# A change to a kernel

A Trainium2 kernel in raw Bass. Each change is traced through the code before it is run; then its result is given, and at the end why.

## The inputs

From the reference program:

~~~python
kernel_name = 'mk_seq_preln_d1_jaxref_r8_37d413'
~~~

The reference program's inputs, by name, type and shape:

~~~text
L0_attn_x: float32 [16, 256, 128]
L0_attn_W_in: float32 [128, 256]
L0_attn_b_in: float32 [256]
L0_attn_W_gate: float32 [128, 256]
L0_attn_b_gate: float32 [256]
L0_attn_conv_w: float32 [256, 1, 4]
L0_attn_conv_b: float32 [256]
L0_attn_A_log: float32 [256, 16]
L0_attn_D_skip: float32 [256]
L0_attn_W_delta: float32 [256, 256]
L0_attn_b_delta: float32 [256]
L0_attn_W_B: float32 [256, 16]
L0_attn_W_C: float32 [256, 16]
L0_attn_W_out: float32 [256, 128]
L0_attn_b_out: float32 [128]
L0_ffn_Wqkv: float32 [6, 128, 3072]
L0_ffn_q_scale: float32 [6, 64]
L0_ffn_k_scale: float32 [6, 64]
L0_ffn_Wo: float32 [6, 1024, 128]
L0_ffn_ln_g: float32 [6, 128]
L0_ffn_ln_b: float32 [6, 128]
L0_ffn_W1: float32 [6, 128, 682]
L0_ffn_b1: float32 [6, 682]
L0_ffn_W2: float32 [6, 341, 128]
L0_ffn_b2: float32 [6, 128]
~~~

## The kernel

This version passes the check below. Parts that the changes do not touch are left out, as marked.

~~~python
import concourse.bass as bass
from concourse import mybir
from contextlib import ExitStack
BATCH, SEQ, DIM = 16, 256, 128
TOKENS = BATCH * SEQ
P = 128
GROUP = 512
GROUPS = TOKENS // GROUP
SEQ_PER_GROUP = GROUP // SEQ
CHUNKS = SEQ // P
D_INNER, D_STATE, CONV = 256, 16, 4
MT = D_INNER // P
DEPTH, HEADS, HEAD, WINDOW = 6, 16, 64, 32
INNER = HEADS * HEAD
HALF = HEAD // 2
PAIRS = HEADS // 2
HID = int(DIM * 4 * 2 / 3)
HT = [(m * P, min(P, HID - m * P)) for m in range((HID + P - 1) // P)]
NHT = len(HT)
NLN = 4
SPAN = 2 * WINDOW
STEPS = 2
STEP_PAIRS = PAIRS // STEPS
STEP_HEADS = 2 * STEP_PAIRS
UNITS = 4
STEP_COLS = INNER // STEPS
V_BUF = 4
TS_BUF = 4
LAYER = BATCH * UNITS
# ... lines 30 to 32 left out
LAG_STAGE, LAG_MEAN, LAG_VAR, LAG_NORMED = 17, 19, 21, 22
# ... lines 34 to 36 left out
def layer_slots(e, body):
    for k in range(TURN):
        body(0, k)
    with e.Fori(0, DEPTH - 1) as l:
        for k in range(TURN, TURN + LAYER):
            body(l, k)
    for k in range(TURN, max(FINAL) + 1):
        body(DEPTH - 1, k)
# ... lines 45 to 71 left out
def build(nc, t, out):
# ... lines 73 to 75 left out
    with ctx:
# ... lines 77 to 83 left out
        def item(e, s, n):
            e.wait_ge(s[0], n + (1 + s[1]))
        def slot(e, s, n):
            e.wait_ge(s[0], n + 1)
# ... lines 88 to 90 left out
        ds = bass.ds
        x1T = sb("x1T", [P, TOKENS])
        xT = sb("xT", [P, TOKENS])
# ... lines 94 to 96 left out
        meanw = sb("meanw", [P, P])
        mask = sb("mask", [P, 2 * SPAN], bf16)
        base_q = sb("base_q", [P, CHUNKS, 2, HEAD])
        base_k = sb("base_k", [P, CHUNKS, 2, HEAD])
        tab_q = sb("tab_q", [P, CHUNKS, 2, HEAD])
        tab_k = sb("tab_k", [P, CHUNKS, 2, HEAD])
        scale_q = sb("scale_q", [P, DEPTH, HEAD])
        scale_k = sb("scale_k", [P, DEPTH, HEAD])
# ... lines 105 to 112 left out
        xs = [sb(f"xs{u}", [P, SEQ]) for u in range(2)]
# ... lines 114 to 123 left out
        arena = sb("arena", [P, ARENA])
        at = [0]
        def cut(cols):
            a = arena[:, at[0]:at[0] + cols]
            at[0] += cols
            assert at[0] <= ARENA, at[0]
            return a
        kT = [cut(PAIRS * (WINDOW + SEQ)).rearrange("p (a t) -> p a t", a=PAIRS) for _ in range(2)]
        vs = [cut(CHUNKS * STEP_COLS).rearrange("p (c n) -> p c n", c=CHUNKS) for _ in range(V_BUF)]
        prob = [cut(2 * STEP_HEADS * SPAN).rearrange("p (h t) -> p h t", t=SPAN) for _ in range(2)]
        ts = [cut(INNER).rearrange("p (h e) -> p h e", h=HEADS) for _ in range(TS_BUF)]
        ffn_at = at[0]
        xc, sq2, rstd = ([cut(GROUP)] for _ in range(3))
        attention_at = at[0]
        qT = [cut(PAIRS * SEQ).rearrange("p (a t) -> p a t", a=PAIRS) for _ in range(2)]
        vn = [cut(CHUNKS * STEP_COLS).rearrange("p (c n) -> p c n", c=CHUNKS) for _ in range(V_BUF)]
        probT = cut(STEP_HEADS * P).rearrange("p (h a t) -> p h a t", h=2, a=STEP_PAIRS)
        oT = cut(STEP_PAIRS * SEQ).rearrange("p (a t) -> p a t", a=STEP_PAIRS)
        sq = [cut(INNER) for _ in range(2)]
        tu = cut(2 * INNER).rearrange("p (s h e) -> p s h e", s=2, h=HEADS)
# ... lines 144 to 146 left out
        for buffers in (xc, sq2, rstd):
            buffers += [cut(GROUP) for _ in range(NLN - 1)]
        xtok = [tu.rearrange("p s h e -> p (s h e)")[:, GROUP * u:GROUP * u + GROUP].rearrange("p (c f) -> p c f", f=DIM) for u in range(2)]
        fin = [sq[0][:, GROUP * u:GROUP * u + GROUP] for u in range(2)]
        at[0] = 0
# ... lines 152 to 165 stand in the diff
        at[0] = ffn_at
        cacc, zabs, zexp, zpos, delta, dx, gated = ([cut(GROUP) for _ in range(MT)] for _ in range(7))
        zlog = zexp
        dbx = [cut(GROUP) for _ in range(NH_BUF)]
        hst = [cut(GROUP) for _ in range(NHC)]
        c_sb = [x.rearrange("p s t -> p (s t)")[:, 0:GROUP] for x in xz]
        PAD = SEQ + CONV - 1
        xz_of = [xz, [arena[:, ffn_at + 14 * GROUP + m * SEQ_PER_GROUP * PAD:ffn_at + 14 * GROUP + (m + 1) * SEQ_PER_GROUP * PAD]
                      .rearrange("p (s t) -> p s t", s=SEQ_PER_GROUP) for m in range(MT)]]
        cacc_of = [cacc, hst[0:MT]]
        hc = cacc + [cut(GROUP) for _ in range(NHC - MT)]
        r1 = cut(GROUP)
        r2 = cut(GROUP)
        bc_parts = cut(GROUP // 2).bitcast(bf16)
# ... lines 180 to 185 stand in the diff
        TRB = ctx.enter_context(nc.psum_tensor("trb", [P, 512], f32))
        SC = ctx.enter_context(nc.psum_tensor("sc", [P, 2 * 512], f32))
        OB = ctx.enter_context(nc.psum_tensor("ob", [P, 2 * 512], f32))
        bank = [QK[:, 0:512], QK[:, 512:1024], VOB[:, :], TRB[:, :], SC[:, 0:512], SC[:, 512:1024], OB[:, 0:512], OB[:, 512:1024]]
        dA = [bank[2][:, :], bank[3][:, :]]
        const_in = sem("const_in")
        lpar_in = sem("lpar_in")
# ... lines 193 to 235 left out
        y_step = sem("y_step", NHC)
# ... lines 237 to 239 left out
        mo_used = sem("mo_used", 1)
        p_mean = sem("p_mean")
        p_xc = sem("p_xc")
        p_sq = sem("p_sq")
        p_var = sem("p_var")
        p_log = sem("p_log", 1)
        p_rstd = sem("p_rstd")
        p_out = sem("p_out", 1)
# ... lines 248 to 251 left out
        tabs_done = sem("tabs_done")
        lpar_done = sem("lpar_done")
        xs_ready = sem("xs_ready")
# ... lines 255 to 260 left out
        roped = sem("roped", 2)
# ... lines 262 to 265 left out
        vproj_done = sem("vproj_done", 2 * UNITS)
# ... lines 267 to 286 left out
        y_done = sem("y_done", 1)
        x_next = sem("x_next", GROUPS)
        f_sum = sem("f_sum")
        f_turned = sem("f_turned", 2)
        f_ready = sem("f_ready", 2)
# ... lines 292 to 297 stand in the diff
        SKIP = {5: 0, 7: 1}
        BC = {10: 0, 11: 1}
        Z_ABS, Z_POS, Z_EXP, Z_LOG = range(4)
        PIECES = {5: ((Z_ABS, 0),), 9: ((Z_POS, 0), (Z_EXP, 0)), 11: ((Z_LOG, 0), (Z_ABS, 1)), 13: ((Z_POS, 1), (Z_EXP, 1))}
        SQUARE_AT, ROOT_AT = 5, 7
        PAIR = 2 * MT - 1
        PRODUCTS = D_STATE // 2 * PAIR + 1
        KEPT = D_STATE // 2 - 1
        def products(n):
            return n // 2 * PAIR + (PAIR if n % 2 else MT) + (1 if n == D_STATE - 1 else 0)
# ... lines 308 to 312 left out
        def group_loop(e, first, last, body):
            with e.Fori(first, last) as i:
# ... lines 315 to 319 left out
        def _(sp):
# ... lines 321 to 349 left out
            with nc.allow_non_contiguous_dma("small parameters, once"):
                for dst, src in vectors:
                    sp.dma_start(dst, src.rearrange("l p -> p l")).then_inc(lpar_in[0], 16)
                for dst, src in ((scale_q, t["L0_ffn_q_scale"]), (scale_k, t["L0_ffn_k_scale"])):
                    sp.dma_start(dst[:], src.unsqueeze(0).to_broadcast([P, DEPTH, HEAD])).then_inc(lpar_in[0], 16)
            def load_qkv(l, n):
                cols = slice(n * INNER, n * INNER + INNER)
                sp.dma_start(wqkv[:, cols], t["L0_ffn_Wqkv"][ds(l, 1), :, cols].rearrange("o p n -> p (o n)")).then_inc(wqkv_in[n][0], 16)
            def load_wo(l):
                sp.dma_start(wo[:], t["L0_ffn_Wo"][ds(l, 1), :, :].rearrange("o (a p) n -> p (o a) n", p=P)).then_inc(wo_in[0], 16)
            def load_w1(l):
                sp.dma_start(w1[:], t["L0_ffn_W1"][ds(l, 1), :, :].rearrange("o p n -> p (o n)")).then_inc(w1_in[0], 16)
            def load_w2(l):
# ... lines 363 to 365 left out
                sp.dma_start(w2[0:hn, NHT - 1:NHT, :], t["L0_ffn_W2"][ds(l, 1), h0:HID, :].rearrange("o p n -> p o n")).then_inc(w2_in[0], 16)
# ... lines 367 to 409 left out
        N_LPAR = 16 * (3 + 2 * NHT + 2)
        @block.gpsimd
        def _(pool):
# ... lines 413 to 417 left out
            for u in range(2):
                nc.gpsimd.memset(hid_last[u][:], 0.0)
                nc.gpsimd.memset(xs[u][:, 0:1], 0.0)
            nc.gpsimd.memset(xs2[:, :, 0:1], 0.0)
            for m in range(MT):
                nc.gpsimd.memset(xz_of[1][m][:, :, 0:CONV - 1], 0.0)
                last = nc.gpsimd.memset(xz[m][:, :, 0:CONV - 1], 0.0)
            last.then_inc(cleared[0], 1)
            def scan_group(g):
                for n in range(D_STATE):
                    if n % 2 and n < D_STATE - 1:
# ... lines 429 to 431 left out
                        item(pool, scan_done, g * (D_STATE * MT) + (k - NH_BUF)) if k >= NH_BUF else None
                        nc.gpsimd.tensor_tensor(dbx[k % NH_BUF], dx[MT - 1], b_sb, ALU.mult).then_inc(dbx_pool[0], 1)
                    item(pool, c_kept, g * D_STATE + n)
                    for m in range(MT):
                        k = n * MT + m
                        item(pool, scan_done, g * (D_STATE * MT) + k)
                        slot(pool, y_step, g * (D_STATE * MT) + k)
# ... lines 439 to 445 stand in the diff
                last = nc.gpsimd.memset(vs[n][0:WINDOW, 0, :], 0.0)
            last.then_inc(cleared[0], 1)
            def add_halves(U, B, u, c, j):
                slot(pool, tr_done, U * 2 + 1)
                for h in range(2):
# ... lines 451 to 453 left out
            def scale(U, B, u, c, j):
                item(pool, summed, U * 2 + 1)
                pool.wait_ge(r_done[0], U + 1)
                for h in range(2):
                    part = ts[c * 2 + j][:, 8 * h:8 * h + 8, :]
                    nc.gpsimd.tensor_tensor(part, part, rnorm[j][:, 8 * h:8 * h + 8].unsqueeze(2).to_broadcast([P, 8, HEAD]), ALU.mult) \
                        .then_inc(scaled[0], 1)
            def normalise(s, B, u, j, n):
                pool.wait_ge(rinv_ready[0], s + 1)
                for h in range(2):
                    part = prob[n % 2][:, STEP_HEADS * h:STEP_HEADS * h + STEP_HEADS, :]
                    nc.gpsimd.tensor_tensor(part, part, rinv[n % 2][:, STEP_HEADS * h:STEP_HEADS * h + STEP_HEADS].unsqueeze(2)
                                            .to_broadcast([P, STEP_HEADS, SPAN]), ALU.mult).then_inc(normed[0], 1)
# ... lines 467 to 476 left out
        def _(act_e):
            A = nc.scalar.activation
# ... lines 479 to 481 left out
            def norms_of(g0):
                for u in range(NLN):
                    item(act_e, ln_xc, g0 + u)
                    A(sq2[u], xc[u], ACT.Square).then_inc(ln_sq[0], 1)
                for u in range(NLN):
                    item(act_e, ln_var, g0 + u)
                    slot(act_e, ln_out, g0 + u)
                    A(rstd[u], bank[NLN + u][:], ACT.Ln, bias=eps[:, 0:1]).then_inc(ln_log[0], 1)
                    item(act_e, ln_log, g0 + u)
                    A(rstd[u], rstd[u], ACT.Exp, scale=-0.5).then_inc(ln_rstd[0], 1)
            group_loop(act_e, 0, GROUPS // NLN, lambda i: norms_of(i * NLN))
            def open_conv(g, u, first=False):
                for m in range(MT):
                    item(act_e, in_done, g * (2 * MT) + m)
                    slot(act_e, conv_done, g * MT + m)
                    A(xz_of[u][m][:, :, CONV - 1:], bank[m].rearrange("p (s t) -> p s t", t=SEQ), ACT.Identity,
                      bias=mpar[:, m, B_IN:B_IN + 1]).then_inc(in_used[m][0], 1)
                for m in range(MT):
# ... lines 500 to 502 left out
                    A(cacc_of[u][m].rearrange("p (s t) -> p s t", t=SEQ), xz_of[u][m][:, :, CONV - 1:], ACT.Identity,
                      scale=conv_w[:, m, CONV - 1:CONV], bias=mpar[:, m, CONV_B:CONV_B + 1]).then_inc(conv_open[0], 1)
# ... lines 505 to 508 left out
            def close_conv(g, u):
                for m in range(MT):
                    item(act_e, conv_done, g * MT + m)
                    A(act[m][:, ds(g * GROUP, GROUP)], cacc_of[u][m], ACT.Silu).then_inc(act_done[0], 1)
            act_e.wait_ge(const_in[0], N_CONST)
            A(a_neg, a_neg, ACT.Exp).then_inc(a_done[0], 1)
# ... lines 515 to 524 left out
            def prepare(g, piece, m):
                if piece == Z_ABS:
                    item(act_e, d_done, g * MT + m)
                    A(zabs[m], bank[6 + m][:], ACT.Abs, bias=mpar[:, m, B_DELTA:B_DELTA + 1]).then_inc(z_abs[0], 1)
                elif piece == Z_POS:
                    A(zpos[m], bank[6 + m][:], ACT.Relu, bias=mpar[:, m, B_DELTA:B_DELTA + 1]).then_inc(z_pos[0], 1)
                elif piece == Z_EXP:
                    item(act_e, z_abs, g * MT + m)
                    A(zexp[m], zabs[m], ACT.Exp, scale=-1.0).then_inc(z_exp[0], 1)
                else:
                    item(act_e, z_exp, g * MT + m)
                    A(zlog[m], zexp[m], ACT.Ln, bias=1.0).then_inc(z_log[0], 1)
            def split(g):
                item(act_e, bc_done, g)
                A(bc_parts, bank[6][:], ACT.Copy).then_inc(bc_step[0], 1)
                item(act_e, bc_step, g * 4 + 1)
# ... lines 541 to 552 stand in the diff
            def scan_group(g, first, last):
                def decay(n, m):
                    k = n * MT + m
                    if n == 0:
                        item(act_e, delta_done, g * MT + m)
                    act_e.wait_ge(scan_done[0], g * (D_STATE * MT) + (k + 1))
                    d3 = delta[m].rearrange("p (s t) -> p s t", t=SEQ)
                    a3 = dA[k % NDA].rearrange("p (s t) -> p s t", t=SEQ)
                    A(a3[:, :, 1:], d3[:, :, 1:], ACT.Exp, scale=a_neg[:, m, n:n + 1]).then_inc(dA_done[0], 1)
                def keep_b(n):
                    item(act_e, dbx_done, g * PRODUCTS + (products(n) - 1))
                    slot(act_e, dbx_pool, g * KEPT + n // 2)
                    A(b_sb, bank[0][:], ACT.Copy).then_inc(b_kept[0], 1)
                def keep_c(n):
                    item(act_e, c_ready, g * D_STATE + n)
                    slot(act_e, hc0_done, g * D_STATE + n)
                    slot(act_e, hc1_done, g * D_STATE + n)
                    A(c_sb[n % 2], bank[1][:], ACT.Copy).then_inc(c_kept[0], 1)
# ... lines 571 to 574 left out
                for n in range(1, D_STATE, 2):
                    decay(n, 1)
                    if n < D_STATE - 1:
                        keep_b(n)
                    keep_c(n)
                    if n + 1 < D_STATE:
                        decay(n + 1, 0)
# ... lines 582 to 587 stand in the diff
                            root_of(g + -1)
                        decay(n + 1, 1)
                        keep_c(n + 1)
                        decay(n + 2, 0)
                if not last:
                    prepare(g + 1, Z_LOG, 1)
                    split(g + 1)
            item(act_e, a_done, 1)
            for piece in (Z_ABS, Z_POS, Z_EXP, Z_LOG):
                for m in range(MT):
                    prepare(0, piece, m)
# ... lines 599 to 606 stand in the diff
                    cols = slice(512 * h, 512 * h + 512)
                    act_e.wait_ge(proj_done[0], U * 2 + h + 1)
                    A(sq[j][:, cols], QK[:, cols], ACT.Square).then_inc(sq_ready[0], 1)
            def norms(U, B, u, c, j):
                act_e.wait_ge(ssqc_ready[0], U + 1)
                A(lnv[j][:], ssqc[j][:], ACT.Ln, scale=LN_SCALE).then_inc(ln_done[0], 1)
                act_e.wait_ge(ln_done[0], U + 1)
                slot(act_e, scaled, U * 2 + 1)
                A(rnorm[j][:], lnv[j][:], ACT.Exp, scale=-0.5).then_inc(r_done[0], 1)
            def turned(U, B, u, c, j, h):
                if h == 0:
                    slot(act_e, s_done, B * STEPS + 1)
                item(act_e, tr_done, U * 2 + h)
                at_col = c * P + (WINDOW if j else 0)
                A((qT, kT)[j][u][:, 4 * h:4 * h + 4, at_col:at_col + P], TRB.rearrange("p (a t) -> p a t", a=4), ACT.Copy) \
                    .then_inc(tr_evac[0], 1)
            def v_evac(V, n, c):
                item(act_e, vproj_done, V)
                if c == 0:
                    slot(act_e, pv_done, n[0])
                A(vn[n[1] % V_BUF][:, c, :], VOB[:, :], ACT.Copy).then_inc(v_ready[0], 1)
            def exps(s, B, u, j, n):
                item(act_e, sub_done, s)
                A(prob[n % 2], prob[n % 2], ACT.Exp).then_inc(exp_done[0], 1)
            def probs_evac(s, B, u, j, n):
                for h in range(2):
                    item(act_e, pt_done, s * 2 + h)
                    A(probT[:, h], OB[:, 512 * h:512 * h + 512].rearrange("p (a t) -> p a t", a=STEP_PAIRS), ACT.Copy).then_inc(pt_evac[0], 1)
            def out_evac(s, B, u, j, n):
                item(act_e, pv_done, s)
                slot(act_e, wo_done, s)
# ... lines 638 to 649 stand in the diff
                A(xs2[0:64], x3[0:64], ACT.Copy)
                A(xs2[64:P, :, 1:SEQ], x3[64:P, :, 0:SEQ - 1], ACT.Copy).then_inc(ln_in[0], 1)
            def gelu(group, n, m, done, col):
                h0, hn = HT[m]
                act_e.wait_ge(up_done[0], n * (2 * NHT) + done + 1)
                if m == 0:
                    slot(act_e, y_done, n)
                A(gl(group, m)[0:hn], SC[0:hn, col:col + 512], ACT.Gelu, bias=lpar[0:hn, 3 + NHT + m:4 + NHT + m]).then_inc(gelu_done[0], 1)
            def layer_slot(l, k):
# ... lines 659 to 662 left out
                drain = isinstance(l, int) and l == DEPTH - 1 and k >= LAYER - PER_GROUP + LAG_UP[0]
# ... lines 664 to 674 left out
                if at_:
                    item(act_e, ln_xc, at_[1] + GROUPS)
                    A(sq2[0], xc[0], ACT.Square).then_inc(ln_sq[0], 1)
                at_ = group_at(l, k, LAG_VAR)
                if at_:
                    item(act_e, ln_var, at_[1] + GROUPS)
                    item(act_e, ln_out, at_[1] + (GROUPS - 1))
                    A(rstd[0], bank[2][:], ACT.Ln, bias=eps[:, 0:1]).then_inc(ln_log[0], 1)
                    item(act_e, ln_log, at_[1] + GROUPS)
                    A(rstd[0], rstd[0], ACT.Exp, scale=-0.5).then_inc(ln_rstd[0], 1)
# ... lines 685 to 700 left out
                if k % UNITS == 2:
                    at_ = unit_at(l, k, -2)
                    if at_:
                        stage_x(at_[1], at_[2], (k + 2) // UNITS % BATCH, l + (k + 2) // LAYER)
# ... lines 705 to 712 left out
            def with_final(l, k):
                layer_slot(l, k)
                g = final_at(l, k)
                if g is not None:
                    item(act_e, f_turned, g)
                    if g < 2:
                        item(act_e, summed, LAST_UNIT * 2 + 1)
# ... lines 720 to 729 stand in the diff
            give_credits(dve, [p_out, ln_xc, ln_out, dbx_done, scan_done, mo_used,
                               ssq_done, roped, sub_done, x_next, conv_done])
            for g in range(GROUPS):
                item(dve, x_turned, g)
                V.tensor_copy(x1T[:, g * GROUP:(g + 1) * GROUP], bank[g][:]).then_inc(x_kept[0], 1)
            def plain_norm(g0, dst):
                def body(i):
                    for u in range(NLN):
                        item(dve, ln_mean, i * NLN + (g0 + u))
                        slot(dve, ln_out, i * NLN + (g0 + u))
                        V.tensor_tensor(xc[u], x1T[:, ds((i * NLN + u) * GROUP, GROUP)], bank[u][:], ALU.subtract).then_inc(ln_xc[0], 1)
                    for u in range(NLN):
                        item(dve, ln_rstd, i * NLN + (g0 + u))
                        V.tensor_tensor(dst[:, ds((i * NLN + u) * GROUP, GROUP)], xc[u], rstd[u], ALU.mult).then_inc(ln_out[0], 1)
# ... lines 744 to 748 left out
            V.tensor_scalar(a_neg, a_neg, -1.0, None, ALU.mult).then_inc(a_done[0], 1)
            dve.wait_ge(ident_in[0], 16)
            for m in range(MT):
                V.tensor_scalar(skip[m], ident[:], mpar[:, m, D_SK:D_SK + 1], None, ALU.mult).then_inc(skip_made[0], 1)
# ... lines 753 to 766 left out
            steps = D_STATE * MT
            def inputs(g):
                cols = ds(g * GROUP, GROUP)
                item(dve, bc_step, g * 4)
                V.tensor_tensor(r1, bank[6][:], bc_parts, ALU.subtract).then_inc(bc_step[0], 1)
                for m in range(MT):
                    item(dve, z_log, g * MT + m)
                    item(dve, z_pos, g * MT + m)
                    V.tensor_tensor(delta[m], zpos[m], zlog[m], ALU.add).then_inc(delta_done[0], 1)
                item(dve, bc_step, g * 4 + 2)
                V.tensor_tensor(r2[0:32], r1[0:32], bc_parts[0:32], ALU.subtract).then_inc(bc_step[0], 1)
                for m in range(MT):
                    item(dve, delta_done, g * MT + m)
                    V.tensor_tensor(dx[m], delta[m], act[m][:, cols], ALU.mult).then_inc(dx_done[0], 1)
            def gate(g):
                cols = ds(g * GROUP, GROUP)
                slot(dve, mo_done, g)
# ... lines 784 to 789 stand in the diff
                V.scalar_tensor_tensor(out=x1T[:, cols], in0=bank[7][:], scalar=mpar[:, 0, B_OUT:B_OUT + 1], in1=x1T[:, cols],
                                       op0=ALU.add, op1=ALU.add).then_inc(mo_used[0], 1)
            def products_of(g, n, halves):
                item(dve, b_ready, g * D_STATE + n)
                for m in halves:
# ... lines 795 to 799 left out
                    V.tensor_tensor(dbx[k % NH_BUF], dx[m], bank[0][:], ALU.mult).then_inc(dbx_done[0], 1)
            def scan_of(g, n, m):
                k = n * MT + m
                item(dve, dA_done, g * steps + k)
                if n % 2 and m and n < D_STATE - 1:
                    item(dve, dbx_pool, g * KEPT + n // 2)
                else:
                    item(dve, dbx_done, g * PRODUCTS + (products(n) - (1 if n % 2 and n < D_STATE - 1 else MT - m)))
                slot(dve, (hc0_done, hc1_done)[m], g * D_STATE + n)
                V.tensor_tensor_scan(hst[k % NHC], dA[k % NDA], dbx[k % NH_BUF], 0.0, ALU.mult, ALU.add).then_inc(scan_done[0], 1)
# ... lines 810 to 819 stand in the diff
                    if n == ADD_AT and not first:
                        add_output(g + -1)
                    if n == CENTRE_AT and not first:
                        centre_output(g + -1)
                    if n % 2 == 0 and n:
# ... lines 825 to 828 left out
                    elif n % 2:
                        products_of(g, n, range(MT - 1 if n < D_STATE - 1 else MT))
                        scan_of(g, n, 0)
                    else:
                        products_of(g, n, range(MT))
                        for m in range(MT):
                            scan_of(g, n, m)
                scan_of(g, D_STATE - 1, MT - 1)
                if not last:
# ... lines 838 to 855 stand in the diff
                for h in range(2):
                    heads = slice(8 * h, 8 * h + 8)
                    src = QK[:, 512 * h:512 * h + 512].rearrange("p (h e) -> p h e", h=8)
                    dve.wait_ge(sq_ready[0], U * 2 + h + 1)
                    V.tensor_tensor(tu[:, 0, heads], src, tab[:, c, 0:1, :].to_broadcast([P, 8, HEAD]), ALU.mult)
                    V.tensor_tensor(swapped(tu[:, 1, heads]), src.rearrange("p h (s e) -> p h s e", s=2),
                                    tab[:, c, 1:2, :].rearrange("p o (s e) -> p o s e", s=2).to_broadcast([P, 8, 2, HALF]),
                                    ALU.mult).then_inc(roped[0], 1)
            def square_sums(U, B, u, c, j):
                V.tensor_reduce(ssq[j][:], sq[j].rearrange("p (h e) -> p h e", h=HEADS), op=ALU.add, axis=AX.X).then_inc(ssq_done[0], 1)
                item(dve, ssq_done, U)
                V.tensor_scalar(ssqc[j][:], ssq[j][:], NORM_FLOOR, None, ALU.max).then_inc(ssqc_ready[0], 1)
            def maxima(s, B, u, j, n):
                item(dve, s_done, s)
                scores = SC[:, :].rearrange("p (h t) -> p h t", t=SPAN)
                V.reduce_max(mx[n % 2][:], scores, AX.X).then_inc(mx_done[0], 1)
                slot(dve, pt_done, s * 2 + 1)
                dve.wait_ge(mx_done[0], s + 1)
                V.tensor_tensor(prob[n % 2], scores, mx[n % 2][:, :].unsqueeze(2).to_broadcast([P, 2 * STEP_HEADS, SPAN]), ALU.subtract) \
                    .then_inc(sub_done[0], 1)
            def sums(s, B, u, j, n):
                dve.wait_ge(exp_done[0], s + 1)
                V.tensor_reduce(rsum[n % 2][:], prob[n % 2], op=ALU.add, axis=AX.X).then_inc(sum_done[0], 1)
                dve.wait_ge(sum_done[0], s + 1)
                V.reciprocal(rinv[n % 2][:], rsum[n % 2][:]).then_inc(rinv_ready[0], 1)
            def add_x(s, B, u, j, n, col):
# ... lines 882 to 885 left out
                V.tensor_tensor(xT[:, cols], VOB[:, 0:SEQ], xT[:, cols], ALU.add).then_inc(x_added[0], 1)
            def hidden(group, n, m, done, col):
# ... lines 888 to 890 left out
                V.scalar_tensor_tensor(out=gl(group, m)[0:hn], in0=SC[0:hn, col:col + 512], scalar=lpar[0:hn, 3 + m:4 + m], in1=gl(group, m)[0:hn],
                                       op0=ALU.add, op1=ALU.mult).then_inc(hid_done[0], 1)
            def add_y(group, n):
                item(dve, y_done, n)
                cols = slice(group * GROUP, group * GROUP + GROUP)
                V.scalar_tensor_tensor(out=xT[:, cols], in0=SC[:, 0:512], scalar=lpar[:, 2:3], in1=xT[:, cols], op0=ALU.add, op1=ALU.add) \
                    .then_inc(x_next[0], 1)
            def layer_slot(l, k):
# ... lines 899 to 905 left out
                if unit and k % LAYER < UNITS:
                    dve.wait_ge(tabs_done[0], (l + k // LAYER) * UNITS + k % LAYER + 1)
# ... lines 908 to 913 left out
                if at_:
                    item(dve, ln_mean, at_[1] + GROUPS)
                    V.tensor_tensor(xc[0], xs2.rearrange("p s t -> p (s t)"), bank[2][:], ALU.subtract).then_inc(ln_xc[0], 1)
# ... lines 917 to 929 left out
                if ahead and not isinstance(l, int) and LAYER - UNITS <= (k - 1) % LAYER:
                    item(dve, roped, ahead[0] * 2 + 1)
                    layer_table(l + 1, ahead[3], ahead[4])
                at_ = group_at(l, k, LAG_NORMED)
                if at_:
                    if at_[0] == 0:
                        layer = l + (k - LAG_NORMED) // LAYER
                        V.tensor_copy(lpar[:], lpar_all[:, ds(layer, 1), :].rearrange("p o n -> p (o n)")).then_inc(lpar_done[0], 1)
                        item(dve, lpar_done, layer)
                    item(dve, ln_rstd, at_[1] + GROUPS)
                    V.scalar_tensor_tensor(out=xc[0], in0=xc[0], scalar=lpar[:, 0:1], in1=rstd[0], op0=ALU.mult, op1=ALU.mult) \
                        .then_inc(ln_aff[0], 1)
                    item(dve, ln_aff, at_[1])
                    V.tensor_scalar(xnT[:, at_[0] * GROUP:at_[0] * GROUP + GROUP], xc[0], lpar[:, 1:2], None, ALU.add).then_inc(ln_out[0], 1)
            def with_final(l, k):
                layer_slot(l, k)
                g = final_at(l, k)
                if g is not None:
                    cols = slice(g * GROUP, g * GROUP + GROUP)
                    item(dve, x_next, (DEPTH - 1) * GROUPS + g)
# ... lines 950 to 962 stand in the diff
            MM = nc.tensor.matmul
            def turn(out_, in_, **kw):
                k = in_.shape[0]
                return MM(out_, lhsT=in_, rhs=ident[0:k, 0:k], is_transpose=True, **kw)
            pe.wait_ge(ident_in[0], 16)
            for g in range(GROUPS):
                pe.wait_ge(x_in[g][0], 16)
                for c in range(GROUP // P):
                    last = turn(bank[g][:, c * P:(c + 1) * P], x_tokens[g][:, c, :], start=True, stop=True)
                last.then_inc(x_turned[0], 1)
            pe.wait_ge(cleared[0], 1)
            def norms_of(i, g0):
                for u in range(NLN):
                    slot(pe, ln_xc, i * NLN + (g0 + u))
                    MM(bank[u][:], lhsT=meanw[:], rhs=x1T[:, ds((i * NLN + u) * GROUP, GROUP)], start=True, stop=True).then_inc(ln_mean[0], 1)
                for u in range(NLN):
                    item(pe, ln_sq, i * NLN + (g0 + u))
                    slot(pe, ln_log, i * NLN + (g0 + u))
                    MM(bank[NLN + u][:], lhsT=meanw[:], rhs=sq2[u], start=True, stop=True).then_inc(ln_var[0], 1)
            item(pe, x_kept, GROUPS - 1)
            group_loop(pe, 0, GROUPS // NLN, lambda i: norms_of(i, 0))
            def mamba_in(g):
                rhs = xnT[:, ds(g * GROUP, GROUP)]
                for n in range(2 * MT):
# ... lines 987 to 989 left out
                    MM(bank[n][:], lhsT=w[:, m * P:(m + 1) * P], rhs=rhs, start=True, stop=True).then_inc(in_done[0], 1)
# ... lines 991 to 1002 left out
            def bc_product(g, k):
                if k == 0:
                    item(pe, z_pos, g * MT)
                mm = MM(bank[6][:], lhsT=w_bc[:, k, :], rhs=act[k][:, ds(g * GROUP, GROUP)], start=k == 0, stop=k == MT - 1)
                if k == MT - 1:
                    mm.then_inc(bc_done[0], 1)
            def output_product(g, m, after, log=None):
                if m == 0:
                    item(pe, z_pos, after * MT + 1)
                    if log is not None:
                        slot(pe, p_log, log)
                item(pe, g_done, g * MT + m)
                mm = MM(bank[7][:], lhsT=w_out[:, m, :], rhs=gated[m], start=m == 0, stop=m == MT - 1)
                if m == MT - 1:
                    mm.then_inc(mo_done[0], 1)
            def mean_of(j):
                item(pe, mo_used, j)
                MM(bank[7][:], lhsT=meanw[:], rhs=x1T[:, ds(j * GROUP, GROUP)], start=True, stop=True).then_inc(p_mean[0], 1)
            def var_of(j):
                item(pe, p_sq, j)
                MM(bank[7][:], lhsT=meanw[:], rhs=psq, start=True, stop=True).then_inc(p_var[0], 1)
            def scan_group(g, first, last):
                def spread_b(n):
                    pe.wait_ge(dbx_done[0], g * PRODUCTS + (products(n - 1) if n else 0) + MT)
                    if n:
                        pe.wait_ge(b_kept[0], g * KEPT + n // 2 + 1)
                    MM(bank[0][:], lhsT=sel[:, n, :], rhs=bc_parts, start=True, stop=True).then_inc(b_ready[0], 1)
                def spread_c(n):
                    slot(pe, c_kept, g * D_STATE + n)
                    MM(bank[1][:], lhsT=sel[:, D_STATE + n, :], rhs=bc_parts, start=True, stop=True).then_inc(c_ready[0], 1)
# ... lines 1033 to 1035 left out
                for n in range(D_STATE + 1):
                    if n + 1 < D_STATE:
                        spread_b(n + 1)
                    for m in range(MT):
                        k = (n - 1) * MT + m
                        if k >= 0:
                            item(pe, (hc0_done, hc1_done)[m], g * D_STATE + (n - 1))
                            if n == 1:
                                item(pe, g_done, (g + -1) * MT + m) if not first else None
                            MM(bank[4 + m][:], lhsT=ident[:], rhs=hc[k % NHC], start=n == 1, stop=n == D_STATE).then_inc(y_step[0], 1)
                    if n + 1 < D_STATE:
                        spread_c(n + 1)
                    if n in OUTPUT and not first:
                        output_product(g + -1, OUTPUT[n], g, g + -1)
                    if n in DELTA and not last:
                        delta_product(g + 1, *DELTA[n], None if first else g + -1)
                    if n == MEAN_AT and not first:
                        mean_of(g + -1)
                    if n == VAR_AT and not first:
                        var_of(g + -1)
                    if n in SKIP:
                        m = SKIP[n]
                        MM(bank[4 + m][:], lhsT=skip[m], rhs=act[m][:, ds(g * GROUP, GROUP)], start=False, stop=False)
                    if n in BC and not last:
# ... lines 1060 to 1062 left out
            for n in range(2 * MT):
                item(pe, in_used[n], GROUPS - 1)
            for m in range(MT):
                for k in range(MT):
                    delta_product(0, m, k)
# ... lines 1068 to 1078 stand in the diff
                for a in range(4):
                    last = turn(TRB[:, a * P:(a + 1) * P], ts[c * 2 + j][:, 8 * h + 2 * a:8 * h + 2 * a + 2, :].rearrange("p h e -> p (h e)"),
                                start=True, stop=True)
                last.then_inc(tr_done[0], 1)
            def unit(U, B, u, c, j):
                if c == 0 and j == 0:
                    pe.wait_ge(xs_ready[0], B + 1)
                for h in range(2):
                    slot(pe, roped, U * 2 + h)
                    col = j * INNER + h * 512
                    MM(QK[:, 512 * h:512 * h + 512], lhsT=xs[u][:, c * P:(c + 1) * P], rhs=wqkv[:, col:col + 512], start=True, stop=True) \
                        .then_inc(proj_done[0], 1)
            def v_unit(V, u, c, j):
                slot(pe, v_ready, V)
                col = 2 * INNER + j * STEP_COLS
                MM(VOB[:, :], lhsT=xs[u][:, c * P:(c + 1) * P], rhs=wqkv[:, col:col + STEP_COLS], start=True, stop=True).then_inc(vproj_done[0], 1)
# ... lines 1095 to 1098 left out
            def scores(s, B, u, j, n, up0, up1, up2, down):
# ... lines 1100 to 1116 left out
                for a in range(STEP_PAIRS):
                    for b, g, t0 in windows():
                        for h in range(2):
                            d, col = slice(64 * h, 64 * h + 64), 512 * h + a * 2 * SPAN + b * SPAN
                            last = MM(SC[32 * g:32 * g + 32, col:col + SPAN], lhsT=qT[u][d, STEP_PAIRS * j + a, t0:t0 + WINDOW],
                                      rhs=kT[u][d, STEP_PAIRS * j + a, t0:t0 + SPAN], start=False, stop=True, skip_group_check=True)
                last.then_inc(s_done[0], 1)
            def probs_turn(s, B, u, j, n):
                slot(pe, o_evac, s * 2 + 1)
                for h in range(2):
                    pe.wait_ge(normed[0], s * 2 + h + 1)
                    for a in range(STEP_PAIRS):
                        src = prob[n % 2][:, (h * STEP_PAIRS + a) * 2:(h * STEP_PAIRS + a) * 2 + 2, :].rearrange("p b t -> p (b t)")
                        last = turn(OB[:, 512 * h + a * P:512 * h + a * P + P], src, start=True, stop=True)
                    last.then_inc(pt_done[0], 1)
            def values(s, B, u, j, n):
# ... lines 1133 to 1135 left out
                for a in range(STEP_PAIRS):
                    for g in range(4):
                        v = (vn if g % 2 else vs)[n % V_BUF]
                        for b in range(2):
                            for h in range(2):
                                d, keys, col = slice(64 * h, 64 * h + 64), slice(64 * b, 64 * b + 64), 512 * b + a * P + g * WINDOW
                                last = MM(OB[d, col:col + WINDOW], lhsT=v[keys, g // 2, (2 * a + h) * HEAD:(2 * a + h + 1) * HEAD],
                                          rhs=probT[keys, h, a, g * WINDOW:(g + 1) * WINDOW], start=True, stop=True, skip_group_check=True)
                last.then_inc(pv_done[0], 1)
            def project(s, B, u, j, n):
                pe.wait_ge(o_evac[0], s * 2 + 2 + o_evac[1])
                for a in range(STEP_PAIRS):
                    last = MM(VOB[:, 0:SEQ], lhsT=wo[:, STEP_PAIRS * j + a, :], rhs=oT[:, a, :], start=a == 0, stop=a == STEP_PAIRS - 1)
                last.then_inc(wo_done[0], 1)
            def up(group, n, parts, scored):
# ... lines 1151 to 1161 left out
                for b, part in enumerate(parts):
                    h0, hn = HT[part % NHT]
                    col = h0 + (HID if part >= NHT else 0)
                    MM(SC[0:hn, 512 * b:512 * b + 512], lhsT=w1[:, col:col + hn], rhs=rhs, start=True, stop=True).then_inc(up_done[0], 1)
            def down_product(group, n, scored):
# ... lines 1167 to 1169 left out
                for m in range(NHT):
                    last = MM(SC[:, 0:512], lhsT=w2[:, m, :], rhs=gl(group, m), start=m == 0, stop=m == NHT - 1)
                last.then_inc(y_done[0], 1)
            def layer_slot(l, k):
# ... lines 1174 to 1181 left out
                if var:
# ... lines 1183 to 1185 left out
                    MM(VOB[:, :], lhsT=meanw[:], rhs=sq2[0], start=True, stop=True).then_inc(ln_var[0], 1)
# ... lines 1187 to 1193 left out
                if mean:
# ... lines 1195 to 1197 left out
                    MM(VOB[:, :], lhsT=meanw[:], rhs=xs2.rearrange("p s t -> p (s t)"), start=True, stop=True).then_inc(ln_mean[0], 1)
# ... lines 1199 to 1245 left out
            def with_final(l, k):
                layer_slot(l, k)
                g = final_at(l, k)
                if g is not None:
                    item(pe, f_sum, g)
                    item(pe, roped, LAST_UNIT * 2 + 1)
                    slot(pe, f_ready, g)
# ... lines 1253 to 1259 stand in the diff
          'L0_ffn_Wo', 'L0_ffn_ln_g', 'L0_ffn_ln_b', 'L0_ffn_W1', 'L0_ffn_b1', 'L0_ffn_W2', 'L0_ffn_b2']
def constants():
    import numpy as np
    bf = mybir.dt.np(mybir.dt.bfloat16)
    f = np.float32
# ... lines 1265 to 1269 left out
    sel = np.zeros((P, 2 * D_STATE, P))
    for n in range(2 * D_STATE):
        sel[[n, 32 + n, 64 + n], n, :] = 1.0
    out["sel"] = sel.astype(bf)
    half = np.arange(0, HEAD, 2, dtype=f)
    inv_freq = (f(1.0) / np.power(f(10000.0), half / f(HEAD))).astype(f)
    pos = np.arange(SEQ, dtype=f)
    freqs = (pos[:, None] * inv_freq[None, :]).astype(f)
    freqs = np.concatenate([freqs, freqs], -1).astype(np.float64)
    base = ((half + f(0.4 * HEAD)) / f(1.4 * HEAD)).astype(f)
# ... lines 1280 to 1283 left out
    for name, sc in (("rope_q", scale * 8.0), ("rope_k", 1.0 / scale)):
        tab = np.stack([np.cos(freqs) * sc, np.sin(freqs) * sc * sign], 1) * 2.0 ** 16
# ... lines 1286 to 1302 left out
~~~

## The check

Each version is built for the chip and then run in the instruction-level simulator with its race detector on. The run must end, and the outputs must be finite and agree with the reference within bounds. A version can fail by a data race, a semaphore race, a deadlock, NaN or inf, wrong values, a read of memory that it has not written, or a refusal by the build. The simulator fills memory that was never written with NaN and refuses most reads of bytes that still belong to an earlier tile.

## Change 1, to the kernel above

~~~diff
--- before.py
+++ after.py
@@ -152,14 +152,14 @@
         act = [cut(TOKENS) for _ in range(MT)]
         x_tokens = [act[0][:, g * GROUP:(g + 1) * GROUP].rearrange("p (c f) -> p c f", f=DIM) for g in range(GROUPS)]
         NDA, NH_BUF, NHC = 2, 4, 4
+        w_out = cut(MT * DIM).rearrange("p (k n) -> p k n", k=MT)
+        mpar = cut(8 * MT).rearrange("p (m k) -> p m k", m=MT)
         xz = [cut(SEQ_PER_GROUP * (SEQ + CONV - 1)).rearrange("p (s t) -> p s t", s=SEQ_PER_GROUP) for _ in range(MT)]
         w_in = cut(D_INNER)
         w_gate = cut(D_INNER)
         w_delta = cut(MT * D_INNER).rearrange("p (k n) -> p k n", k=MT)
         w_bc = cut(MT * P).rearrange("p (k n) -> p k n", k=MT)
-        w_out = cut(MT * DIM).rearrange("p (k n) -> p k n", k=MT)
         conv_w = cut(MT * CONV).rearrange("p (m k) -> p m k", m=MT)
-        mpar = cut(8 * MT).rearrange("p (m k) -> p m k", m=MT)
         a_neg = cut(MT * D_STATE).rearrange("p (m n) -> p m n", m=MT)
         sel = cut(2 * D_STATE * P // 2).bitcast(bf16).rearrange("p (n m) -> p n m", n=2 * D_STATE)
         assert at[0] <= ffn_at
@@ -180,6 +180,8 @@
         b_sb = cut(GROUP)
         skip = [cut(P) for _ in range(MT)]
         pxc, psq, prstd = (cut(GROUP) for _ in range(3))
+        def norm_space(j):
+            return (xc[0], sq2[0], rstd[0]) if isinstance(j, int) and j == GROUPS - 1 else (pxc, psq, prstd)
         sgate = [xT, xnT]
         QK = ctx.enter_context(nc.psum_tensor("qk", [P, INNER], f32))
         VOB = ctx.enter_context(nc.psum_tensor("vob", [P, 512], f32))
@@ -292,6 +294,8 @@
         f_out = [sem(f"f_out{u}") for u in range(2)]
         block = ctx.enter_context(nc.Block())
         ADD_AT, CENTRE_AT = 3, 5
+        FIRST_X_AT = 9
+        AT_OUTPUT, AT_MEAN, AT_CENTRE, AT_VAR, AT_ROOT, AT_SCALED, AT_X = 0, 1, 2, 3, 4, 5, 8
         OUTPUT = {0: 0, 1: 1}
         DELTA = {2: (0, 0), 4: (0, 1), 8: (1, 0), 9: (1, 1)}
         MEAN_AT, VAR_AT = 3, 6
@@ -439,7 +443,7 @@
                         nc.gpsimd.tensor_tensor(hc[k % NHC], hst[k % NHC], c_sb[n % 2], ALU.mult) \
                             .then_inc((hc0_done, hc1_done)[m][0], 1)
             group_loop(pool, 0, GROUPS, scan_group)
-            item(pool, mo_used, GROUPS - 1)
+            item(pool, y_step, GROUPS * D_STATE * MT - (2 * NHC))
             for u in range(2):
                 nc.gpsimd.memset(kT[u][:, :, 0:WINDOW], 0.0)
             for n in range(V_BUF):
@@ -541,12 +545,20 @@
                 A(bc_parts[0:64], r1[0:64], ACT.Copy).then_inc(bc_step[0], 1)
                 item(act_e, bc_step, g * 4 + 3)
                 A(bc_parts[0:32], r2[0:32], ACT.Copy).then_inc(bc_split[0], 1)
+            def stage_x(B, u, place, layer):
+                slot(act_e, x_next, layer * GROUPS + place // SEQ_PER_GROUP)
+                act_e.wait_ge(vproj_done[0], B * UNITS + UNITS)
+                col = place * SEQ
+                A(xs[u][0:64, :], xT[0:64, col:col + SEQ], ACT.Copy)
+                A(xs[u][64:P, 1:SEQ], xT[64:P, col:col + SEQ - 1], ACT.Copy).then_inc(xs_ready[0], 1)
             def square_of(j):
                 item(act_e, p_xc, j)
+                pxc, psq, prstd = norm_space(j)
                 A(psq, pxc, ACT.Square).then_inc(p_sq[0], 1)
             def root_of(j):
                 item(act_e, p_var, j)
                 slot(act_e, p_out, j)
+                pxc, psq, prstd = norm_space(j)
                 A(prstd, bank[7][:], ACT.Ln, bias=eps[:, 0:1]).then_inc(p_log[0], 1)
                 item(act_e, p_log, j)
                 A(prstd, prstd, ACT.Exp, scale=-0.5).then_inc(p_rstd[0], 1)
@@ -582,6 +594,9 @@
                         if not last:
                             for piece, m in PIECES.get(n, ()):
                                 prepare(g + 1, piece, m)
+                        if n == FIRST_X_AT and last:
+                            item(act_e, p_out, 0)
+                            stage_x(0, 0, 0, 0)
                         if n == SQUARE_AT and not first:
                             square_of(g + -1)
                         if n == ROOT_AT and not first:
@@ -599,8 +614,6 @@
             split(0)
             item(act_e, dA_clear, NDA - 1)
             scan_loop(act_e, scan_group)
-            square_of(GROUPS - 1)
-            root_of(GROUPS - 1)
             def squares(U, B, u, c, j):
                 slot(act_e, ssq_done, U)
                 for h in range(2):
@@ -638,12 +651,6 @@
                 for b in range(2):
                     dst = oT.rearrange("p a (c b t) -> p a c b t", c=CHUNKS, b=2)[:, :, :, b]
                     A(dst, OB[:, 512 * b:512 * b + 512].rearrange("p (a c t) -> p a c t", a=STEP_PAIRS, c=CHUNKS), ACT.Copy).then_inc(o_evac[0], 1)
-            def stage_x(B, u, place, layer):
-                slot(act_e, x_next, layer * GROUPS + place // SEQ_PER_GROUP)
-                act_e.wait_ge(vproj_done[0], B * UNITS + UNITS)
-                col = place * SEQ
-                A(xs[u][0:64, :], xT[0:64, col:col + SEQ], ACT.Copy)
-                A(xs[u][64:P, 1:SEQ], xT[64:P, col:col + SEQ - 1], ACT.Copy).then_inc(xs_ready[0], 1)
             def stage_norm(group, n):
                 act_e.wait_ge(x_added[0], n * (SEQ_PER_GROUP * STEPS) + SEQ_PER_GROUP * STEPS)
                 x3 = xT[:, group * GROUP:group * GROUP + GROUP].rearrange("p (s t) -> p s t", t=SEQ)
@@ -720,10 +727,17 @@
                     else:
                         act_e.wait_ge(f_out[g % 2][0], g // 2 * 16)
                     A(xtok[g % 2], bank[g % 2].rearrange("p (c f) -> p c f", f=DIM), ACT.Copy).then_inc(f_ready[0], 1)
+            def with_last_norm(l, k):
+                with_final(l, k)
+                if isinstance(l, int) and l == 0:
+                    if k == AT_CENTRE:
+                        square_of(GROUPS - 1)
+                    if k == AT_ROOT:
+                        root_of(GROUPS - 1)
+                    if k == AT_X:
+                        item(act_e, p_out, GROUPS - 1)
             act_e.wait_ge(cleared[0], 2)
-            item(act_e, p_out, GROUPS - 1)
-            stage_x(0, 0, 0, 0)
-            layer_slots(act_e, with_final)
+            layer_slots(act_e, with_last_norm)
         @block.vector
         def _(dve):
             V = nc.vector
@@ -784,6 +798,9 @@
                 for m in range(MT):
                     item(dve, y_step, g * steps + (steps - MT + m))
                     V.tensor_tensor(gated[m], bank[4 + m][:], sgate[m][:, cols], ALU.mult).then_inc(g_done[0], 1)
+            def layer_table(layer, c, j):
+                tab, base, sc = (tab_q, tab_k)[j], (base_q, base_k)[j], (scale_q, scale_k)[j]
+                V.tensor_tensor(tab[:, c], base[:, c], sc[:, ds(layer, 1), :].to_broadcast([P, 2, HEAD]), ALU.mult).then_inc(tabs_done[0], 1)
             def add_output(g):
                 cols = ds(g * GROUP, GROUP)
                 item(dve, mo_done, g)
@@ -810,10 +827,12 @@
             def centre_output(j):
                 item(dve, p_mean, j)
                 item(dve, mo_used, j)
+                pxc, psq, prstd = norm_space(j)
                 V.tensor_tensor(pxc, x1T[:, ds(j * GROUP, GROUP)], bank[7][:], ALU.subtract).then_inc(p_xc[0], 1)
             def scale_output(j):
                 item(dve, g_done, j * MT + (MT - 1))
                 item(dve, p_rstd, j)
+                pxc, psq, prstd = norm_space(j)
                 V.tensor_tensor(xT[:, ds(j * GROUP, GROUP)], pxc, prstd, ALU.mult).then_inc(p_out[0], 1)
             def scan_group(g, first, last):
                 for n in range(D_STATE):
@@ -838,18 +857,17 @@
                     inputs(g + 1)
                 if not first:
                     scale_output(g + -1)
+                if last:
+                    dve.wait_ge(lpar_in[0], N_LPAR)
+                    for c in range(CHUNKS):
+                        for j in range(2):
+                            layer_table(0, c, j)
                 gate(g)
             for n in range(NDA):
                 item(dve, in_used[2 + n], GROUPS - 1)
                 V.memset(dA[n].rearrange("p (s t) -> p s t", t=SEQ)[:, :, 0:1], 0.0).then_inc(dA_clear[0], 1)
             inputs(0)
             scan_loop(dve, scan_group)
-            add_output(GROUPS - 1)
-            centre_output(GROUPS - 1)
-            scale_output(GROUPS - 1)
-            def layer_table(layer, c, j):
-                tab, base, sc = (tab_q, tab_k)[j], (base_q, base_k)[j], (scale_q, scale_k)[j]
-                V.tensor_tensor(tab[:, c], base[:, c], sc[:, ds(layer, 1), :].to_broadcast([P, 2, HEAD]), ALU.mult).then_inc(tabs_done[0], 1)
             def rope(U, B, u, c, j):
                 tab = (tab_q, tab_k)[j]
                 slot(dve, summed, U * 2 + 1)
@@ -950,13 +968,19 @@
                     item(dve, ssq_done, LAST_UNIT)
                     slot(dve, f_turned, g)
                     V.tensor_tensor(fin[g % 2], x1T[:, cols], xT[:, cols], ALU.add).then_inc(f_sum[0], 1)
-            dve.wait_ge(lpar_in[0], N_LPAR)
+            def with_last_norm(l, k):
+                with_final(l, k)
+                if isinstance(l, int) and l == 0:
+                    if k == AT_OUTPUT:
+                        add_output(GROUPS - 1)
+                    if k == AT_CENTRE:
+                        centre_output(GROUPS - 1)
+                    if k == AT_SCALED:
+                        scale_output(GROUPS - 1)
+                    if k == AT_X:
+                        item(dve, p_out, GROUPS - 1)
             dve.wait_ge(cleared[0], 2)
-            for c in range(CHUNKS):
-                for j in range(2):
-                    layer_table(0, c, j)
-            item(dve, p_out, GROUPS - 1)
-            layer_slots(dve, with_final)
+            layer_slots(dve, with_last_norm)
         @block.tensor
         def _(pe):
             give_credits(pe, [y_step, mo_done, vproj_done, tr_done, s_done, pt_done, pv_done, wo_done, y_done, f_turned])
@@ -1068,11 +1092,6 @@
             for k in range(MT):
                 bc_product(0, k)
             scan_loop(pe, scan_group)
-            for m in range(MT):
-                output_product(GROUPS - 1, m, GROUPS - 1, GROUPS - 1)
-            mean_of(GROUPS - 1)
-            var_of(GROUPS - 1)
-            item(pe, p_out, GROUPS - 1)
             def transposes(U, B, u, c, j, h):
                 slot(pe, tr_evac, U * 2 + h)
                 item(pe, scaled, U * 2 + h)
@@ -1253,7 +1272,19 @@
                     for c in range(GROUP // P):
                         last = turn(bank[g % 2][:, c * P:(c + 1) * P], fin[g % 2][:, c * P:(c + 1) * P], start=True, stop=True)
                     last.then_inc(f_turned[0], 1)
-            layer_slots(pe, with_final)
+            def with_last_norm(l, k):
+                with_final(l, k)
+                if isinstance(l, int) and l == 0:
+                    if k == AT_OUTPUT:
+                        for m in range(MT):
+                            output_product(GROUPS - 1, m, GROUPS - 1, GROUPS - 1)
+                    if k == AT_MEAN:
+                        mean_of(GROUPS - 1)
+                    if k == AT_VAR:
+                        var_of(GROUPS - 1)
+                    if k == AT_SCALED:
+                        item(pe, p_log, GROUPS - 1)
+            layer_slots(pe, with_last_norm)
 _NAMES = ['L0_attn_x', 'L0_attn_W_in', 'L0_attn_b_in', 'L0_attn_W_gate', 'L0_attn_b_gate', 'L0_attn_conv_w',
           'L0_attn_conv_b', 'L0_attn_A_log', 'L0_attn_D_skip', 'L0_attn_W_delta', 'L0_attn_b_delta', 'L0_attn_W_B',
           'L0_attn_W_C', 'L0_attn_W_out', 'L0_attn_b_out', 'L0_ffn_Wqkv', 'L0_ffn_q_scale', 'L0_ffn_k_scale',
~~~

### Trace

1. The diff, in order.
- `w_out` and `mpar` move to just behind `act` in the arena.
- `norm_space(j)` gives group 7 the buffers `xc[0]`, `sq2[0]`, `rstd[0]` instead of `pxc`, `psq`, `prstd`.
- Constants `FIRST_X_AT` and `AT_*` are new.
- Pool's wait before its `kT`/`vs` memsets becomes `item(pool, y_step, 248)` instead of `mo_used` 7.
- ACT: `stage_x` is defined earlier, and its first call moves into the last scan group at n = 9. `square_of(7)` and `root_of(7)` go to slots 2 and 4.
- DVE: `layer_table(0,..)` moves into the last scan group. Output, centre and scale of group 7 go to slots 0, 2 and 5.
- PE: output product, mean and variance of group 7 (`bank[7]`) go to slots 0, 1 and 3, with a `p_log` wait at 5.
- The `p_out` wait goes to slot 8 on ACT and DVE.

2. Arena columns. `kT` 0–4608, `vs` to 8704, `prob` to 10752, `ts` to 14848 (`ffn_at`). `xc[0]` runs to 15360, `sq2[0]` to 15872, `rstd[0]` to 16384. `qT` runs to 20480, `vn` to 24576, `probT` to 25600, `oT` to 26624, `sq` to 28672, `tu` to 30720. Scan side: `act` 0–8192, `w_out` 8192–8448, `mpar` to 8464, `xz` to 9500, weights to 12868. From 14848: `cacc` to 15872, `zabs` to 16896, `zexp` to 17920, `zpos` to 18944, `delta` to 19968, `dx` to 20992, `gated` to 22016, `dbx` to 24064, `hst` to 26112, the rest of `hc` to 27136. `r1`, `r2`, `bc_parts`, `b_sb`, `skip` end at 29184; `pxc`, `psq`, `prstd` end at 30720.

3. Do Pool's earlier memsets damage live data? They cover `kT[u][:, :, 0:WINDOW]` and `vs[n][0:WINDOW, 0, :]`. The last is `vs[3]` chunk 0, columns 7680–8192. `w_out` starts at 8192, so only `act` is hit. The last PE readers of `act` are the `SKIP` products at n = 5 and 7 of group 7. `item(pool, y_step, 248)` means the 249th y product: 248 − 224 = 24, scan index 12, issued at PE loop n = 13. The Trainium skill's TensorE page says matmuls start and complete in program order, so the skips are finished. DVE's read of `act` in `inputs(7)` precedes `scan_done`, which Pool has awaited. The wait cannot hang: Pool's own `slot(pool, y_step, 255)` with four credits already asked for 252 products.

4. Who overwrites `w_out` and `mpar`? Both lie in `vs[3]` chunk 1, which belongs to step 3, that is batch 1. Its projection on PE needs batch 1's staged input, issued from slot 4 on. `output_product` reads `w_out` at PE slot 0. `add_output` reads `mpar` at DVE slot 0 and increments `mo_used`, which `mean_of` awaits on PE at slot 1. Both readers therefore precede the value projection that feeds `vs[3]`.

5. Are `xc[0]`, `sq2[0]`, `rstd[0]` free? The first two are `cacc` = `hc[0]`, `hc[1]`. Pool writes them and the y products read them. `centre_output(7)` waits `p_mean`, behind all y products on PE; `square_of(7)` waits `p_xc`. `rstd[0]` is `zabs[0]`, touched only by ACT. Attention leaves these alone until the feed-forward norm, whose lags start at 17, after the slot-8 `p_out` waits. Meanwhile `rope` writes `tu` over `pxc` and `prstd` of group 6, but `scale_output(6)` ran earlier on DVE, before the `layer_table` calls whose `tabs_done` DVE waits for ahead of `rope`, and `root_of(6)` awaited `p_var` before `prstd` was ready. This closes.

6. `gated` (20992–22016) is `vn[0]` chunk 1 and `vn[1]` chunk 0. Could `v_evac` write it before `output_product(7)` reads it? V = 0 writes `vn[0]` chunk 0, which is `dx[1]`, finished before the last y product. V = 1 writes one of the gated halves, but ACT awaits its `vproj_done`. With one value unit per slot, that product is behind slot 0's output product in the PE queue. The lines placing `v_unit` are left out; the printed ones show no earlier placement.

7. PSUM at slot 0, with PE's `p_out` wait gone. `unit(0)` writes `QK` = banks 0 and 1. Their last readers are `products_of(7, 15)` on DVE and `keep_c(15)` on ACT; both precede `hc0_done`/`hc1_done` of n = 15, which the last y products await. VOB and TRB are `dA`, read by scans 30 and 31, also before those increments. SC (banks 4 and 5) is read by `gate(7)`, whose `g_done` PE awaits at slot 0. Scores need all four q/k units of a sequence, so they come after it.

8. OB: `bank[7]` is `OB[:, 512:1024]`. Read by `add_output`, then `mean_of` waits `mo_used`. Read by `centre_output`, then `var_of` waits `p_sq`, which follows `p_xc`. Read by `Ln` in `root_of`, then PE waits `p_log` 7 at slot 5. The first `probs_turn` needs `scores(0)`, the softmax and the normalisation, so it falls after slot 5. Bank use is ordered.

9. Deadlock by hand. PE 0 needs `z_pos` 15, `p_log` at 8 raw (seven done plus one credit) and `g_done`: all from the scan. DVE 0 needs `mo_done` from PE 0; PE 1 `mo_used` from DVE 0; DVE 2 `p_mean` from PE 1; ACT 2 `p_xc` from DVE 2; PE 3 `p_sq` from ACT 2; ACT 4 `p_var` from PE 3 and `p_out` at 8 raw, seven done; PE 5 `p_log` from ACT 4; DVE 5 `p_rstd`. Each extra follows its slot's ordinary work, and every dependence points to an earlier slot, or to the same slot on another engine in one direction. No cycle. TURN is unseen, but lags up to 22 in the prologue call for a value above 8.

10. `stage_x(0, 0, 0, 0)` at n = 9 of group 7: `item(act_e, p_out, 0)` covers xT columns 0–255, long scaled. `vproj_done` >= 4 is met by its eight credits, `x_next` by its own. `xs[0]` is separate memory; Pool's column-0 memset precedes `cleared` 1, which PE awaited before the norms that feed ACT. At slot 2 batch 1 reads group 0 too; at slot 6 group 1 is covered by `root_of(7)`'s `slot(act_e, p_out, 7)`. Group 7 is read well after slot 8.

11. `layer_table` keeps its `N_LPAR` wait and writes the separate `tab_q`/`tab_k`; `rope` still waits `tabs_done`. `norm_space` gets an int 7 only in slot code; the peeled last scan group passes 6 and loop trips a register, so the three names agree between writer and reader.

12. No fault is found. The riskiest access is the attention's reuse of `gated` and `w_out` space while group 7's output product is pending; the PE queue order behind slot 0, with `vproj_done`, closes it. Some risk stays in the unprinted slot schedule. The forecast is a pass.

Verdict before the run: it passes the check (chance of passing: 83 in 100).

### Result

The version failed with a data race.

~~~text
RaceCondition: Single-core race (core 0)
READ(arena) without proper synchronization with prior op WRITE(arena) which is DVE instruction #644, but this READ is only synchronized with DVE instructions through #642.
Prior Instruction I-9887 : DVE TensorTensor out=[dt.float32@arena_set+29728:[[30976, 128], [64, 8], [-32, 2], [1, 32]]] in=[dt.float32@qk_set:[[1024, 128], [1, 512]], dt.float32@tab_k_set+192:[[256, 128], [0, 8], [1, 64]]] op=AluOpType.mult  update:S[roped]++1
Current Instruction I-13965 :  PE Matmult wait:S[p_sq]>=8 out=[dt.float32@ob_set+512:[[1024, 128], [1, 512]]] in=[dt.float32@arena_set+29696:[[30976, 128], [1, 512]], dt.float32@meanw_set:[[128, 128], [1, 128]]] start_tensor_calc=True stop_tensor_calc=True tile_size=(128, 128) tile_position=(0, 0)  update:S[p_var]++1
~~~

## Trying a fix

The current instruction, a PE Matmult waiting for `p_sq` >= 8 and updating `p_var`, is `var_of(7)`. It reads 512 columns from arena 29696, which is `psq`: `pxc` starts at 29184. The prior DVE write is `rope`'s second product, with `tab_k` offset 192. It starts at 29728, inside `tu[:, 1]`, because `tu` starts at 28672. The change made `square_of(7)` write `sq2[0]` through `norm_space`, but left `rhs=psq` in `var_of`, which is now issued at `AT_VAR`, slot 3. PE thus reads attention data instead of the squares. Step 11's claim that the three names agree fails here. The repair has to make this reader choose the writer's buffer. The other printed users on ACT and DVE already choose it; waiting for `rope` would only order a read of wrong bytes.

~~~diff
--- before.py
+++ after.py
@@ -1045,5 +1045,5 @@
             def var_of(j):
                 item(pe, p_sq, j)
-                MM(bank[7][:], lhsT=meanw[:], rhs=psq, start=True, stop=True).then_inc(p_var[0], 1)
+                MM(bank[7][:], lhsT=meanw[:], rhs=norm_space(j)[1], start=True, stop=True).then_inc(p_var[0], 1)
             def scan_group(g, first, last):
                 def spread_b(n):
~~~

`var_of(7)` will read `sq2[0]`, columns 15360 to 15872, which `square_of(7)` wrote before `p_sq` reached 8. Group 6 still reads `psq`. The feed-forward norm reuses `sq2[0]` only at much later slots, behind the `p_out` waits at slot 8. No count, wait or space total changes. What remains is a second fault in left-out slot code, such as value evacuation over `gated`, which this first race could have hidden; a pass is more likely. Chance of passing: 82 in 100.

The patched version passed the check.

The pass confirms the operand switch as a cure: `var_of(7)` now takes the squares that `p_sq` orders. It adds no wait and gives up no part of the change, and the printed code shows no other use of `psq` to mend. The clean run also shows no second fault behind the race in the left-out slot code. The patched version was not run on a chip.

## Why change 1 failed

The rule comes from the message: a read needs an ordering with the prior write of its bytes. A semaphore wait orders its reader only behind what led to the increment, here the write of another buffer.

Before the change, the program order of the tail protected the old operand. DVE ran `scale_output(GROUPS - 1)`, which awaits `p_rstd` and so follows the variance product, before any `rope`.

A chip would be harmed too (not run): by the code, group 7's variance would come from `rope`'s bytes, whatever the timing, and not from its own squares.

The trace in hindsight. The forecast was wrong at step 11: "so the three names agree between writer and reader." The step checked only which value of `j` reaches `norm_space`, not which functions call it. The diff adds the call in four functions on ACT and DVE and in none on PE.

Step 5 missed it as well. It says "`rope` writes `tu` over `pxc` and `prstd` of group 6" and leaves out `psq`, which lies between those two in step 2's order. It also listed the buffers' writers without asking who reads `sq2[0]` for group 7. Following `p_sq` to its waiter would have led to the old operand.

Step 8 followed `var_of` only through its bank and its wait and did not examine its SBUF operand, so step 12 ranked the wrong access as the riskiest.

To carry over. When a change redirects a scratch buffer by rebinding its name inside each function, list every use of the old name on every engine and check that each one is redirected, above all where the old bytes alias memory that the next phase now writes concurrently.
